# A change to a kernel

A Trainium2 kernel in Tile. Each change is traced through the code before it is run; then its result is given, and at the end why.

## The inputs

From the reference program:

~~~python
kernel_name = 'mk_pixart_seq_d2_seqx_r4_bf32a9'
~~~

The reference program's inputs, by name, type and shape:

~~~text
x: float32 [8, 512, 256]
cond_1024: float32 [8, 256]
ctx_768: float32 [8, 64, 192]
L0_xcond_adaln_w: float32 [2304, 256]
L0_xcond_adaln_b: float32 [2304]
L0_xcond_qn_w: float32 [16]
L0_xcond_qn_b: float32 [16]
L0_xcond_kn_w: float32 [16]
L0_xcond_kn_b: float32 [16]
L0_xcond_ca_in_w: float32 [768, 256]
L0_xcond_ca_in_b: float32 [768]
L0_xcond_ca_out_w: float32 [256, 256]
L0_xcond_ca_out_b: float32 [256]
L0_xcond_cond_w: float32 [256, 192]
L0_xcond_cond_b: float32 [256]
L0_xcond_w1: float32 [1024, 256]
L0_xcond_w3: float32 [1024, 256]
L0_xcond_w2: float32 [256, 1024]
L1_xcond_ln1_w: float32 [256]
L1_xcond_ln1_b: float32 [256]
L1_xcond_g1_w: float32 [256, 256]
L1_xcond_g1_b: float32 [256]
L1_xcond_b1_w: float32 [256, 256]
L1_xcond_b1_b: float32 [256]
L1_xcond_ln2_w: float32 [256]
L1_xcond_ln2_b: float32 [256]
L1_xcond_g2_w: float32 [256, 256]
L1_xcond_g2_b: float32 [256]
L1_xcond_b2_w: float32 [256, 256]
L1_xcond_b2_b: float32 [256]
L1_xcond_sa_wq: float32 [256, 1024]
L1_xcond_sa_wkv: float32 [256, 2048]
L1_xcond_sa_wo: float32 [1024, 256]
L1_xcond_sa_bo: float32 [256]
L1_xcond_ca_lnc_w: float32 [192]
L1_xcond_ca_lnc_b: float32 [192]
L1_xcond_ca_wq: float32 [256, 1024]
L1_xcond_ca_wkv: float32 [192, 2048]
L1_xcond_ca_wo: float32 [1024, 256]
L1_xcond_ca_bo: float32 [256]
L1_xcond_ff_w1: float32 [256, 1024]
L1_xcond_ff_b1: float32 [1024]
L1_xcond_ff_w2: float32 [1024, 256]
L1_xcond_ff_b2: float32 [256]
~~~

## The kernel

This version passes the check below. Parts that the changes do not touch are left out, as marked.

~~~python
from contextlib import ExitStack
import numpy as np
import concourse.bass as bass
import concourse.tile as tile
from concourse import mybir
from concourse.masks import make_identity
from concourse._compat import with_exitstack
F32 = mybir.dt.float32
I32 = mybir.dt.int32
AF = mybir.ActivationFunctionType
ALU = mybir.AluOpType
AX = mybir.AxisListType
ENG = mybir.EngineType
B, N, D, H, T, CD, FF = 8, 512, 256, 16, 64, 192, 1024
P = 128
NT = N // P
# ... lines 17 to 22 stand in the diff
for _name, _w in (("qw", 1), ("qb", 1), ("kw", 1), ("kb", 1), ("bq", 2), ("bk", 2), ("condb", 2),
                  ("ln1w", 2), ("ln1b", 2), ("ln2w", 2), ("ln2b", 2), ("lncw", 2), ("lncb", 2),
                  ("ffb1", 8), ("mask", 8), ("parity", 2)):
# ... lines 26 to 28 left out
_ROWS = {n: (i * D, (i + 1) * D) for i, n in enumerate(("bv", "cab0", "sabo", "cabo", "ffb2"))}
SH_SA, SC_SA, G_SA, SH_CA, SC_CA, G_CA, SH_FF, SC_FF, G_FF = (i * D for i in range(9))
BOUND = 1e18
# ... lines 32 to 61 stand in the diff
    xpool = ctx.enter_context(tc.tile_pool(name="xpool", bufs=1))
    small = ctx.enter_context(tc.tile_pool(name="small", bufs=4))
    dram = ctx.enter_context(tc.tile_pool(name="dram", bufs=2, space=bass.MemoryType.DRAM))
    psum = ctx.enter_context(tc.tile_pool(name="psum", bufs=2, space=bass.MemoryType.PSUM))
    turns, extra = [0], []
    def bank_s():
        return psum.tile([P, 2, 512], F32, tag="S", name="ps_S", bufs=2)
    def bank_o():
        return psum.tile([P, 512], F32, tag="O", name="ps_O", bufs=1)
    def bank_d():
        return psum.tile([P, 512], F32, tag="D", name="ps_D", bufs=1)
    def bank_x():
        turns[0] += 1
        n = turns[0] % (2 + len(extra))
        if n < len(extra):
            return extra[n]()
        return psum.tile([P, 512], F32, tag="X", name="ps_X", bufs=2)
    extra.append(bank_d)
    def mm(o, lhsT, rhs, start=True, stop=True):
        nc.tensor.matmul(o, lhsT, rhs, start=start, stop=stop)
    ident = const.tile([P, P], F32, name="ident")
    make_identity(nc, ident)
# ... lines 84 to 98 left out
        lo, hi = _COLS[name]
        return cols[:, lo:hi]
    def row(name):
        lo, hi = _ROWS[name]
        return rows[:, lo:hi]
    checks = [0]
    def check(src):
        c = checks[0]
        checks[0] += 1
        for i, op in enumerate((ALU.max, ALU.min)):
            nc.vector.tensor_reduce(chk[:, i, c : c + 1], src, AX.X, op)
    xs = [xpool.tile([P, NT, D], F32, name=f"x{b}") for b in range(B)]
    def load_x(b):
        nc.sync.dma_start(xs[b], a["x"][b].rearrange("(t p) d -> p t d", p=P))
    def load_w(name, place, p=P):
        w = wpool.tile([P, 2048], F32, tag=f"w{place}", name=f"w_{name}", bufs=1)
        k = a[name].shape[0] // p
# ... lines 116 to 127 left out
    def rstd_of(var, n, eps):
        r = small.tile([P, 64], F32, tag="rstd", name="rstd")
        nc.vector.tensor_scalar_add(r[:, :n], var, eps)
        nc.gpsimd.tensor_tensor(r[:, :n], r[:, :n], mhalf[:, :n], ALU.pow)
        return r
    def layernorm(dst, src, eps, parts=NT, width=D):
        st = small.tile([P, NT, 6], F32, tag="st", name="st")
        mv = small.tile([P, NT, 2], F32, tag="mv", name="mv")
        for t in range(parts):
            nc.vector.bn_stats(st[:, t, :], src[:, t, :])
            nc.vector.bn_aggr(mv[:, t, :], st[:, t, :])
        r = rstd_of(mv[:, :parts, 1], parts, eps)
        for t in range(parts):
# ... lines 141 to 167 left out
    qk_cols = keep0.tile([P, 2], F32, name="qk_cols")
    modd = dram.tile([B, 9 * D], F32, name="modd")
# ... lines 170 to 175 stand in the diff
    adaw = sp.tile([P, 2, 9 * D], F32, name="adaw")
    scT = sp.tile([P, 2, B], F32, name="scT")
# ... lines 178 to 191 left out
    def load_rest():
        load_k(ctxT, a["ctxT"], 96)
        load_k(condw, a["cond_wT"], 96)
        for j in range(4):
            nc.sync.dma_start(gb[32 * j : 32 * j + B, :], a["gb_b"][:, D * j : D * j + D].to_broadcast([B, D]))
# ... lines 197 to 200 left out
        nc.sync.dma_start(rows, a["rows"].to_broadcast([P, 5 * D]))
# ... lines 202 to 206 left out
    def awake(n):
        ps = bank_o()
        for _ in range(n):
            mm(ps[:, 0:256], ident, chk.rearrange("p i c -> p (i c)"))
# ... lines 211 to 216 left out
    for t in range(NT):
        nc.sync.dma_start(xs[0][:, t, :], a["x"][0][t * P : (t + 1) * P, :])
    nc.vector.memset(mod, 0.0)
# ... lines 220 to 225 stand in the diff
        nc.sync.dma_start(mod[32 * j : 32 * j + B, 0 : 2 * D],
                          a["adaln_b"][:, 2 * D * j : 2 * D * j + 2 * D].to_broadcast([B, 2 * D]))
    nc.sync.dma_start(mod[0:B, 2 * D :], a["adaln_b"][:, 8 * D :].to_broadcast([B, D]))
# ... lines 229 to 233 left out
    nc.vector.tensor_copy(sc0, scT[:, :, 0:1].to_broadcast([P, 2, P]))
# ... lines 235 to 241 left out
        ps = bank_x()
# ... lines 243 to 250 left out
        ps = bank_x()
# ... lines 252 to 257 left out
    def modulation_columns():
        ps = bank_x()
        for c in range(4):
            nc.tensor.transpose(ps[:, c * P : (c + 1) * P], mod[:, c * P : (c + 1) * P], ident)
# ... lines 262 to 268 left out
        ps = bank_x()
# ... lines 270 to 273 left out
        ps = bank_x()
# ... lines 275 to 281 left out
        ps = bank_x()
# ... lines 283 to 293 left out
        ps = bank_x()
# ... lines 295 to 298 left out
    def modulation1_columns():
        ps = bank_x()
        for k in range(2):
            nc.tensor.transpose(ps[:, k * P : (k + 1) * P], gb[:, k * P : (k + 1) * P], ident)
# ... lines 303 to 305 left out
        for (am, bm, lo, w, wb) in ((a1, b1, 0, "ln1w", "ln1b"), (a2, b2, 4, "ln2w", "ln2b")):
# ... lines 307 to 313 left out
    def context1(k):
        ps = bank_x()
        for t in range(4):
            nc.tensor.transpose(ps[:96, t * P : (t + 1) * P], ctx_z[:, t, k * 96 : (k + 1) * 96], ident)
        nc.vector.tensor_scalar(ctxzT[:, k, :], ps[:96, :], col("lncw")[:96, k : k + 1],
                                col("lncb")[:96, k : k + 1], ALU.mult, ALU.add)
    def spread(dst, b, lo, n):
        nc.sync.dma_start(dst, modd[b : b + 1, lo : lo + n].to_broadcast([P, n]))
    def transposed(pool, z, b, am, bm, bufs=2):
        hT = pool.tile([P, 2, N], F32, tag="hT", name="hT", bufs=bufs)
        for k in range(2):
            ps = bank_x()
            for t in range(NT):
                nc.tensor.transpose(ps[:, t * P : (t + 1) * P], z[:, t, k * P : (k + 1) * P], ident)
            nc.scalar.activation(hT[:, k, :], ps, AF.Identity, bias=bm[:, k, b : b + 1], scale=am[:, k, b : b + 1])
        return hT
    def normed_in_pieces(pool, b, eps, take):
# ... lines 331 to 334 left out
        return norm_pieces(rows_, xs[b], eps)
    def normed(pool, b, eps):
        z = pool.tile([P, NT, D], F32, tag="z", name="z", bufs=1)
        layernorm(z, xs[b], eps)
        return z
    def add_row(b, r):
        nc.gpsimd.tensor_tensor(xs[b], xs[b], r[:, None, :].to_broadcast([P, NT, D]), ALU.add)
    def project_tile(ps, j, lhsT, w, nk, t):
        for k in range(nk):
            mm(ps[:, j * D : (j + 1) * D], lhsT(k)[:, t * P : (t + 1) * P], w[:, k, :], k == 0, k == nk - 1)
    def project_out(qp, lhsT, w, nk, take):
        ps = bank_x()
        for j in range(2):
            project_tile(ps, j, lhsT, w, nk, 2 * qp + j)
        take(qp, ps.rearrange("p (j d) -> p j d", j=2))
    def add_to(b):
        def take(qp, ps):
            x = xs[b][:, 2 * qp : 2 * qp + 2, :]
            nc.vector.tensor_tensor(x, ps, x, ALU.add)
        return take
    def add_gated(pool, b, gate):
        def take(qp, ps):
            tmp = pool.tile([P, 2, D], F32, tag="tmp", name="tmp", bufs=1)
            nc.vector.tensor_tensor(tmp, ps, gate[:, None, :].to_broadcast([P, 2, D]), ALU.mult)
            x = xs[b][:, 2 * qp : 2 * qp + 2, :]
            nc.vector.tensor_tensor(x, x, tmp, ALU.add)
        return take
    def flat(d):
        v = d.rearrange({2: "h n -> (h n)", 3: "j e n -> (j e n)"}[len(d.shape)])
        return v.rearrange("(p i) -> p i", p=P)
    blocks = []
    beside = {}
# ... lines 367 to 373 stand in the diff
        def parts(v, c, par):
            hd = slice(8 * c, 8 * c + 8) if par is None else slice(8 * c + par, 8 * c + 8, 2)
# ... lines 376 to 388 stand in the diff
                nc.gpsimd.tensor_tensor(ln, ln, bc[:, None, D : 2 * D].to_broadcast([P, NT, D]), ALU.mult)
                shift = bc[:, 0:D].rearrange("p (h d) -> p h d", d=HD0)
                nc.gpsimd.tensor_tensor(s["hv"], ln.rearrange("p t (h d) -> p t h d", d=HD0),
                                        shift[:, None].to_broadcast([P, NT, H, HD0]), ALU.add)
        def first_modulated(c, par=None):
            lv = parts(s["ln"], c, par)
            n = lv.shape[2]
            hv = s["hv"][:, :, 8 * c : 8 * c + 8] if par is None else s["hv"][:, :, 8 * c + par : 8 * c + 8 : 2]
            sh, sc = (parts(first_mod[:, None, i * D : (i + 1) * D], c, par).to_broadcast([P, NT, n, HD0])
# ... lines 398 to 423 stand in the diff
            (eng or nc.gpsimd).tensor_tensor(z, z, var[:, :, :, None].to_broadcast([P, NT, n, HD0]), ALU.mult)
# ... lines 425 to 433 stand in the diff
            nc.vector.tensor_scalar(k, ps, col("kw"), col("kb"), ALU.mult, ALU.add)
            s[g] = (q, k)
        def block(g, kt):
            c, par = divmod(g, 2)
            pr = {}
            def score():
                q, k = s[g]
                pss = [bank_s() for _ in range(2)]
                for j in range(4):
# ... lines 443 to 449 stand in the diff
                    s["o", g] = bank_o()
                for j in range(4):
                    mm(s["o", g][32 * j : 32 * j + 32, :], s["h"][:, kt, 8 * c + 2 * j + par, :], pr[j // 2][:, j % 2, :],
# ... lines 453 to 481 stand in the diff
                while n in (X0, X1):
                    n += 1
                i = base + n
                blocks[i] = block(g, kt)
# ... lines 486 to 525 stand in the diff
        base = CYCLE * (b + 1)
        def prepare(n):
            if n == 0:
                s["gate"] = gate = wk2.tile([P, D], F32, tag="gate", name="gate", bufs=3)
                spread(gate, b, G_CA, D)
                s["pieces"] = normed_in_pieces(wk2, b, EPS0, lambda z: s.update(z=z))
            s["pieces"][n]()
            if n < 2:
                return
            gate = s["gate"]
            gb = wk2.tile([P, D], F32, tag="gb", name="gb", bufs=1)
            nc.gpsimd.tensor_tensor(gb, gate, row("cab0"), ALU.mult)
            add_row(b, gb)
        def turn():
            s["hT"] = transposed(wk2, s["z"], b, modT[:, 2:4, :], modT[:, 0:2, :])
        def queries(c):
# ... lines 542 to 544 left out
            s[c] = q = wk2.tile([P, N], F32, tag="q0", name="q0", bufs=2)
            nc.vector.tensor_scalar_add(q, ps, col("bq")[:, c : c + 1])
        def block(c):
            def score():
                pss = [bank_s() for _ in range(2)]
                for j in range(4):
# ... lines 551 to 557 stand in the diff
                for j in range(4):
                    mm(o[32 * j : 32 * j + 32, :], vb0[:, b, 4 * c + j, :, :].rearrange("p e d -> p (e d)"),
                       s["p", c, j // 2][:, j % 2, :])
                s["oT", c] = oT = wk2.tile([P, N], F32, tag="oT0", name="oT0")
                nc.scalar.copy(oT, o)
# ... lines 563 to 565 left out
                den = wk2.tile([P, N], F32, tag="den", name="den", bufs=1)
# ... lines 567 to 570 left out
                s["rec", c] = rec = wk2.tile([P, 8 * N // P], F32, tag="rec", name="rec", bufs=2)
                nc.sync.dma_start(rec, flat(dd))
            return Block([score], [value])
        def inverse(c):
            rec = s["rec", c]
            nc.vector.reciprocal(rec, rec)
            s["rb", c] = rb = wk2.tile([P, N], F32, tag="rb", name="rb", bufs=1)
            rd = dram.tile([4, 2, N], F32, tag="rec0", name="rec0")
            nc.sync.dma_start(flat(rd), rec)
            check(rec)
# ... lines 581 to 588 stand in the diff
        for c, n in enumerate((X0, X1)):
            blocks[base + n] = block(c)
            at(base + n + 3, lambda c=c: inverse(c))
            at(base + n + 5, lambda c=c: scaled(c))
        for qp in range(2):
            at(base + CYCLE + 1 + qp, lambda qp=qp: project_out(qp, lambda k: s["oT", k], w_o0, 2,
# ... lines 595 to 601 stand in the diff
                spread(gate, b, G_FF, D)
                s["pieces"] = normed_in_pieces(wk2, b, EPS0, lambda z: s.update(z=z))
            s["pieces"][n]()
        def turn():
            s["hT"] = transposed(wk2, s["z"], b, modT[:, 6:8, :], modT[:, 4:6, :])
        def up(f):
            if f == 0:
                s["hid"] = wk3.tile([P, 8, N], F32, tag="hid", name="hid", bufs=1)
            fs = slice(f * P, (f + 1) * P)
            pss = []
            for w in (w_1, w_3):
                ps = bank_x()
                for k in range(2):
                    mm(ps, w[:, k, fs], s["hT"][:, k, :], k == 0, k == 1)
                pss.append(ps)
            t = wk3.tile([P, N], F32, tag="t", name="t")
            nc.scalar.activation(t, pss[0], AF.Tanh, scale=0.5)
            nc.vector.scalar_tensor_tensor(t, t, 1.0, pss[0], ALU.add, ALU.mult)
            nc.vector.tensor_tensor(s["hid"][:, f, :], pss[1], t, ALU.mult)
        def down(t):
            qp, j = divmod(t, 2)
            if j == 0:
                s["ps"] = bank_x()
# ... lines 625 to 637 stand in the diff
    ctx_pieces = norm_pieces(lambda: ctx_z, ctx_in, EPS1, CD)
    at(-1, load_rest)
    at(-1, lambda: awake(3))
# ... lines 641 to 646 left out
    at(5, lambda: nc.vector.tensor_scalar(bk_even, col("bk"), col("parity")[:, 0:1], 1.0, ALU.mult, ALU.mult))
    at(6, lambda: nc.gpsimd.memset(hs[1][:, :, :, HD0 + 1 : 32], 0.0))
    at(6, lambda: nc.gpsimd.memset(hs[1][:, :, :, HD0 : HD0 + 1], 1.0))
# ... lines 650 to 656 stand in the diff
    at(13, lambda: nc.vector.tensor_copy(c32[:, :, 0:B], cT))
    at(15, modulation1)
# ... lines 659 to 661 left out
    at(3 * CYCLE, modulation1_end)
    k_d = dram.tile([P, NPAIR, B, T], F32, name="k_d", bufs=1)
    v_d = dram.tile([P, NPAIR, B, T], F32, name="v_d", bufs=1)
    def rope_pair(wk, ps, c, sn, shape, dst):
        t1 = wk.tile([P, N], F32, tag="t1", name="t1")
        t2 = wk.tile([P, N], F32, tag="t2", name="t2")
        t1, t2 = (t[:, :].rearrange("p (j n) -> p j n", n=shape[-1]) for t in (t1, t2))
        nc.vector.tensor_tensor(t1, ps, c.to_broadcast(shape), ALU.mult)
        for i in range(2):
            src, d = slice(64 * i, 64 * i + 64), slice(64 - 64 * i, 128 - 64 * i)
            nc.vector.tensor_tensor(t2[d], ps[src], sn[src].to_broadcast([64, *shape[1:]]), ALU.mult)
        nc.gpsimd.tensor_tensor(dst, t1, t2, ALU.add)
    kv1_stack = ExitStack()
    kv1 = {}
    def open_keys1():
        kv1["pool"] = pool = kv1_stack.enter_context(tc.tile_pool(name="kv1", bufs=2))
        kv1["w"] = w = pool.tile([96, 2, H * HD1], F32, name="w_ck", bufs=1)
        load_k(w, a["ca_wk2"], 96)
        for n in ("rope_c", "rope_s2"):
            kv1[n] = t = pool.tile([P, T], F32, name=f"t_{n}", bufs=1)
            nc.sync.dma_start(t, a[n][:, 0:T])
    def keys1(p):
# ... lines 684 to 690 stand in the diff
        nc.sync.dma_start(k_d[:, p], kv1[p].rearrange("p (b t) -> p b t", b=B))
    wk2 = wk3 = w_1 = w_3 = w_2 = None
    wpool = nk = rope_c = rope_s = w_sq = w_sk = w_sv = w_so = ready = None
    def open_cross():
        nonlocal wk2
        sp_stack.close()
        wk2 = l0.enter_context(tc.tile_pool(name="ca0", bufs=2))
        open_keys1()
    def open_ff():
        nonlocal wk3, w_1, w_3, w_2
        kv1_stack.close()
        wk3 = l0.enter_context(tc.tile_pool(name="ff0", bufs=2))
        w_1, w_3, w_2 = (wk3.tile([P, k, n // k], F32, tag=name, name=name, bufs=1)
                         for name, k, n in (("w_1", 2, 2048), ("w_3", 2, 2048), ("w_2", 8, 2048)))
        for w, name in ((w_1, "w1T"), (w_3, "w3T"), (w_2, "w2T")):
            load_k(w, a[name])
    def open_block1():
        nonlocal wpool, nk, rope_c, rope_s, w_sq, w_sk, w_sv, w_so
        sa0.close()
        wpool = ctx.enter_context(tc.tile_pool(name="wpool", bufs=5, side="right"))
        nk = ctx.enter_context(tc.tile_pool(name="nk", bufs=1, side="right"))
# ... lines 712 to 718 left out
        ready = normed(nk, 0, EPS1)
        add_row(0, row("sabo"))
# ... lines 721 to 730 stand in the diff
    at(CYCLE * (B + 1) + 3, first_turn)
    later = []
# ... lines 733 to 735 left out
    for i, fn in later:
        at(i, fn)
    run_blocks(blocks, beside)
# ... lines 739 to 743 left out
    def kv_first():
        w = wpool.tile([P, 2, NPAIR, 2, T], F32, tag="w4", name="kv", bufs=1)
        kvs.append((w[:, 0], w[:, 1]))
# ... lines 747 to 759 left out
        ps = bank_x()
# ... lines 761 to 765 left out
    with tc.tile_pool(name="ph4", bufs=2) as wk:
        NG = H // 4
# ... lines 768 to 770 left out
        def last(slot, fn):
            steps.setdefault(slot, []).append(fn)
        def batch4(b):
            s = {}
            base = 2 * NG * b
# ... lines 776 to 778 left out
            def turn():
                s["hT"] = transposed(nk, s["z"], b, a1, b1, 1)
            def values(half, ts):
# ... lines 782 to 789 left out
            def turned(g, w, tag, pss=None):
                even, odd = pss or (bank_x(), bank_x())
                for e, ps in enumerate((even, odd)):
# ... lines 793 to 805 left out
            def score(g, kt):
# ... lines 807 to 812 left out
                for u in range(2):
                    s["p", g, kt, u] = pr = wk.tile([P, 2, N], F32, tag="p", name="p", bufs=6)
                    nc.scalar.activation(pr, pss[u], AF.Exp, scale=HD1 ** -0.5)
            def value(g, kt):
# ... lines 817 to 832 left out
                if kt == NT - 1:
                    for u in range(2):
                        s["oT", 2 * g + u] = o = wk.tile([P, N], F32, tag="oT", name="oT", bufs=10)
# ... lines 836 to 851 left out
            def inverse(g):
                rec = s["rec", g]
                nc.vector.reciprocal(rec, rec)
                s["inv", g] = d = dram.tile([4, N], F32, tag="rec_d", name="rec_d")
# ... lines 856 to 859 left out
            def inverse_back(g):
                d = s["inv", g]
                for u in range(2):
                    s["rb", g, u] = rb = wk.tile([P, N], F32, tag="rb", name="rb", bufs=3)
                    for e in range(2):
                        queue(g).dma_start(rb[64 * e : 64 * e + 64, :],
                                           d[2 * u + e : 2 * u + e + 1, :].to_broadcast([64, N]))
            def scaled(g, engines=None):
                for u, eng in enumerate(engines or [nc.gpsimd] * 2):
                    o = s["oT", 2 * g + u]
                    eng.tensor_tensor(o, o, s["rb", g, u], ALU.mult)
            def out_tiles(qp):
                project_out(qp, lambda k: s["oT", k], w_so, 8, add_to(b))
            if b:
                last(base - 5, rows_)
                last(base - 3, turn)
                last(base - 3, lambda: queries(0))
                last(base - 2, lambda: values(0, (0, 1)))
                last(base - 2, lambda: keys(0))
                last(base - 1, lambda: values(0, (2, 3)))
# ... lines 880 to 898 left out
        for b, (score, value, sums, inverse, scaled, out_tiles, _) in enumerate(todo):
            base = 2 * NG * b
# ... lines 901 to 943 left out
    with tc.tile_pool(name="ph5", bufs=2) as wk:
        w_f1 = load_w("ff_w1", 1)
        w_f2 = load_w("ff_w2", 3)
        kvs.append(tuple(wk.tile([P, NPAIR, 2, T], F32, name=n, bufs=1) for n in ("kb", "vb")))
# ... lines 948 to 958 left out
        def turn(i):
# ... lines 960 to 1013 left out
        def scaled(b, half):
            s = ss[b]
            for j in range(4):
                p = 4 * half + j
                pr = s["p", p // 2][:, p % 2, :]
# ... lines 1019 to 1023 left out
            project_tile(s["ps"], t % 2, lhsT, w, 8, t)
            if b == B - 1 and w is w_f2 and t > 1:
                x = xs[b][:, t, :]
                nc.vector.tensor_tensor(x, s["ps"][:, (t % 2) * D : (t % 2 + 1) * D], x, ALU.add)
# ... lines 1028 to 1031 left out
        def up(b, ff):
            s = ss[b]
            if ff == 0:
                s["hid"] = wk.tile([P, 8, N], F32, tag="hid", name="hid", bufs=1)
            ps = bank_s()
            for i in range(2):
                f = 2 * ff + i
                for k in range(2):
                    mm(ps[:, i, :], w_f1[:, k, f * P : (f + 1) * P], turned_rows[B + b][:, k, :], k == 0, k == 1)
            for i in range(2):
                f = 2 * ff + i
                nc.scalar.activation(s["hid"][:, f, :], ps[:, i, :], AF.Gelu, bias=col("ffb1")[:, f : f + 1])
        def down(b, t):
            out_tile(b, t, lambda k: ss[b]["hid"][:, k, :], w_f2)
            if b == B - 1 and t > 1:
                nc.sync.dma_start(out[b][P * t : P * t + P], xs[b][:, t, :])
            elif t % 2:
                lo = P * (t - 1)
                nc.sync.dma_start(out[b][lo : lo + 2 * P].rearrange("(t p) d -> p t d", p=P), xs[b][:, t - 1 : t + 1, :])
        def extremes():
            top = small.tile([P, 2], F32, name="top")
# ... lines 1053 to 1108 left out
        def feed_forward():
            good = top = None
            for b in range(B):
# ... lines 1112 to 1123 left out
                if b == 1:
                    top = extremes()
# ... lines 1126 to 1133 left out
        self.scores, self.turns, self.values = scores, turns, values
        self.before, self.after = [], []
def pipeline(items):
    early, late = {}, {}
    for i, it in enumerate(items):
        for lead, fn in it.before:
            early.setdefault(max(i - lead, 0), []).append(fn)
        for lag, fn in it.after:
# ... lines 1142 to 1145 left out
        for fn in early.get(i, []):
# ... lines 1147 to 1154 left out
        for fn in late.get(i, []):
            fn()
        i += 1
def general_path(ctx: ExitStack, tc: tile.TileContext, a: dict, out: bass.AP):
    nc = tc.nc
    const = ctx.enter_context(tc.tile_pool(name="const", bufs=1))
    xpool = ctx.enter_context(tc.tile_pool(name="xpool", bufs=1))
    wpool = ctx.enter_context(tc.tile_pool(name="wpool", bufs=7))
    small = ctx.enter_context(tc.tile_pool(name="small", bufs=4))
    psum = ctx.enter_context(tc.tile_pool(name="psum", bufs=2, space=bass.MemoryType.PSUM))
    def bank(tag, bufs):
        return psum.tile([P, 512], F32, tag=tag, name=f"ps_{tag}", bufs=bufs)
# ... lines 1167 to 1172 left out
    def bank_x():
        return bank("X", 2)
    def mm(o, lhsT, rhs, start=True, stop=True):
        nc.tensor.matmul(o, lhsT, rhs, start=start, stop=stop)
    ident = const.tile([P, P], F32, name="ident")
# ... lines 1178 to 1189 left out
        lo, hi = _COLS[name]
        return cols[:, lo:hi]
    def row(name):
        lo, hi = _ROWS[name]
        return rows[:, lo:hi]
    xs = [xpool.tile([P, NT, D], F32, name=f"x{b}") for b in range(B)]
# ... lines 1196 to 1213 left out
    def layernorm(dst, src, eps, parts=NT, width=D):
# ... lines 1215 to 1231 left out
    with tc.tile_pool(name="setup", bufs=1) as sp:
# ... lines 1233 to 1237 left out
        for lo, hi in ((0, 3 * D), (3 * D, 9 * D)):
# ... lines 1239 to 1276 left out
        for lo in (2, 6):
# ... lines 1278 to 1292 left out
        for (am, bm, lo, w, wb) in ((a1, b1, 0, "ln1w", "ln1b"), (a2, b2, 4, "ln2w", "ln2b")):
# ... lines 1294 to 1312 left out
    w_1, w_3, w_2 = load_w("w1T"), load_w("w3T"), load_w("w2T")
    def spread(dst, b, lo, n):
        ps = bank_x()
        mm(ps[:, :n], selb[:, b, :], mod[:, lo : lo + n])
        nc.scalar.copy(dst, ps[:, :n])
    def softmax_rows(ps, p, den):
        nm = small.tile([P, 1], F32, tag="nm", name="nm")
        nc.vector.tensor_reduce(nm, ps, AX.X, ALU.max, negate=True)
        nc.scalar.activation(p, ps, AF.Exp, bias=nm, accum_out=den)
# ... lines 1322 to 1331 left out
    def turn(p, dst):
        ps = bank_t()
# ... lines 1334 to 1347 left out
        for qp in range(NT // 2):
# ... lines 1349 to 1357 left out
    with tc.tile_pool(name="ph1", bufs=2) as wk:
        items = []
        def batch1(b):
            s = {}
            def norm():
                bc = wk.tile([P, 3 * D], F32, tag="bc", name="bc")
                spread(bc[:, 0 : 2 * D], b, SH_SA, 2 * D)
                spread(bc[:, 2 * D : 3 * D], b, G_SA, D)
                h = wk.tile([P, NT, DX], F32, tag="h", name="h")
                nc.gpsimd.memset(h[:, :, D:DX], 0.0)
                layernorm(h, xs[b], EPS0)
                hx = h[:, :, 0:D]
                nc.gpsimd.tensor_tensor(hx, hx, bc[:, None, D : 2 * D].to_broadcast([P, NT, D]), ALU.mult)
                nc.gpsimd.tensor_tensor(hx, hx, bc[:, None, 0:D].to_broadcast([P, NT, D]), ALU.add)
                z = wk.tile([P, NT, DX], F32, tag="zx", name="zx")
                nc.gpsimd.memset(z[:, :, D:DX], 0.0)
                hv = hx.rearrange("p t (h d) -> p t h d", d=HD0)
                zv = z[:, :, 0:D].rearrange("p t (h d) -> p t h d", d=HD0)
                mean = small.tile([P, NT, H], F32, tag="mean", name="mean", bufs=2)
                nc.vector.tensor_reduce(mean, hv, AX.X, ALU.add)
                nc.vector.tensor_scalar_mul(mean, mean, 1.0 / HD0)
                nc.vector.tensor_tensor(zv, hv, mean[:, :, :, None].to_broadcast([P, NT, H, HD0]), ALU.subtract)
                sq = wk.tile([P, NT, D], F32, tag="tok", name="sq")
                nc.scalar.activation(sq, z[:, :, 0:D], AF.Square)
                var = small.tile([P, NT, H], F32, tag="var", name="var", bufs=2)
                nc.vector.tensor_reduce(var, sq.rearrange("p t (h d) -> p t h d", d=HD0), AX.X, ALU.add)
                nc.vector.tensor_scalar_mul(var, var, 1.0 / HD0)
                r = rstd_of(var.rearrange("p t h -> p (t h)"), NT * H, EPS0)
                rv = r.rearrange("p (t h) -> p t h", t=NT)
                nc.vector.tensor_tensor(zv, zv, rv[:, :, :, None].to_broadcast([P, NT, H, HD0]), ALU.mult)
                s.update(bc=bc, h=h, z=z)
            def queries_keys(g):
                c, par = divmod(g, 2)
                ps = bank_x()
                lo = c * P + par * HD0
                for t in range(NT):
                    nc.tensor.transpose(ps[:, t * P : (t + 1) * P], s["z"][:, t, lo : lo + P], ident)
                q = wk.tile([P, N], F32, tag="q", name="q", bufs=3)
                k = wk.tile([P, N], F32, tag="k", name="k", bufs=3)
                nc.scalar.activation(q, ps, AF.Identity, bias=qk_cols[:, 1:2], scale=qk_cols[:, 0:1])
                nc.vector.tensor_scalar(k, ps, col("kw"), col("kb"), ALU.mult, ALU.add)
                s[g] = (q, k)
            def head(g, j):
                c, par = divmod(g, 2)
# ... lines 1402 to 1428 left out
            def group_end(g):
                oT = wk.tile([P, N], F32, tag="oT", name="oT")
                nc.scalar.copy(oT, s["o", g])
                if g == 0:
                    s["attn"] = wk.tile([P, NT, D], F32, tag="tok", name="attn")
# ... lines 1434 to 1436 left out
            def group_back(g):
                c, par = divmod(g, 2)
                ps = bank_x()
                for t in range(NT):
                    nc.tensor.transpose(ps[:, t * P : (t + 1) * P], s["oT", g][:, t * P : (t + 1) * P], ident)
                o = s["attn"][:, :, c * P : (c + 1) * P].rearrange("p t (j e d) -> p t j e d", j=4, e=2)[:, :, :, par, :]
                i = ps.rearrange("p (t j e) -> p t j e", t=NT, j=4)[:, :, :, 0:HD0]
                nc.vector.tensor_tensor(o, i, s["den", g][:, :, :, None].to_broadcast([P, NT, 4, HD0]), ALU.mult)
                if g == 3:
                    at, x = s["attn"], xs[b]
                    gate = s["bc"][:, None, 2 * D : 3 * D].to_broadcast([P, NT, D])
                    nc.gpsimd.tensor_tensor(at, at, gate, ALU.mult)
                    nc.gpsimd.tensor_tensor(x, x, at, ALU.add)
# ... lines 1450 to 1467 left out
    with tc.tile_pool(name="ph2", bufs=2) as wk:
        items = []
        def batch2(b):
            s = {}
            def prepare():
                gate = wk.tile([P, D], F32, tag="gate", name="gate", bufs=3)
                spread(gate, b, G_CA, D)
                hT = normed_T(wk, xs[b], b, EPS0, modT[:, 2:4, :], modT[:, 0:2, :])
                tsl = slice(b * T, (b + 1) * T)
                for c in range(2):
                    ps = bank_x()
                    for k in range(2):
                        mm(ps, w_q0[:, k, c * P : (c + 1) * P], hT[:, k, :], k == 0, k == 1)
                    q = wk.tile([P, N], F32, tag="q", name="q", bufs=4)
                    nc.vector.tensor_scalar(q, ps, col("bq")[:, c : c + 1], HD0 ** -0.5, ALU.add, ALU.mult)
                    kb = wk.tile([P, 8, T], F32, tag="kb", name="kb", bufs=4)
                    nc.gpsimd.tensor_tensor(kb, kT0[:, None, c, tsl].to_broadcast([P, 8, T]),
                                            col("mask")[:, :, None].to_broadcast([P, 8, T]), ALU.mult)
                    s[c] = (q, kb)
                ps = bank_x()
                for half in range(2):
                    o = ps[half * T : (half + 1) * T, 0:D]
                    for k in range(2):
                        mm(o, kvT[:, k, tsl], wv0[:, k, :], k == 0, False)
                    mm(o, ones[:, :T], row("bv"), False, True)
                vb = wk.tile([P, 8, 2, HD0], F32, tag="vb", name="vb", bufs=3)
                nc.gpsimd.memset(vb, 0.0)
                pv = ps[:, 0:D].rearrange("p (h e d) -> p h e d", e=2, d=HD0)
                for half in range(2):
                    r = slice(half * T, (half + 1) * T)
                    nc.scalar.copy(vb[r, :, half, :], pv[r, :, half, :])
                s.update(gate=gate, vb=vb)
# ... lines 1500 to 1523 left out
            def end(c):
                if c == 0:
                    s["oT"] = wk.tile([P, 2, N], F32, tag="oT", name="oT")
                nc.vector.tensor_copy(s["oT"][:, c, :], s["o", c])
            def add(qp, ps):
                tmp = wk.tile([P, 2, D], F32, tag="tmp", name="tmp")
                nc.vector.tensor_tensor(tmp, ps, s["gate"][:, None, :].to_broadcast([P, 2, D]), ALU.mult)
# ... lines 1531 to 1543 left out
    with tc.tile_pool(name="ph3", bufs=2) as wk:
        def prepare3(b):
            gate = wk.tile([P, D], F32, tag="gate", name="gate")
# ... lines 1547 to 1551 left out
            hid = wk.tile([P, 8, N], F32, tag="hid", name="hid")
# ... lines 1553 to 1564 left out
                tmp = wk.tile([P, 2, D], F32, tag="tmp", name="tmp")
# ... lines 1566 to 1586 left out
        ps = bank_x()
# ... lines 1588 to 1598 left out
    with tc.tile_pool(name="ph4", bufs=2) as wk:
# ... lines 1600 to 1602 left out
            def norm():
                s["hT"] = normed_T(wk, xs[b], b, EPS1, a1, b1)
# ... lines 1605 to 1646 left out
                    s["oT"] = wk.tile([P, 8, N], F32, tag="oT", name="oT", bufs=1)
                nc.vector.tensor_copy(s["oT"][:, p, :], s["o", p])
# ... lines 1649 to 1667 left out
    with tc.tile_pool(name="ph5", bufs=2) as wk:
# ... lines 1669 to 1671 left out
            def norm():
                s["hT"] = normed_T(wk, xs[b], b, EPS1, a1, b1)
# ... lines 1674 to 1717 left out
                        s["oT"] = wk.tile([P, 8, N], F32, tag="oT", name="oT")
# ... lines 1719 to 1734 left out
    with tc.tile_pool(name="ph6", bufs=2) as wk:
# ... lines 1736 to 1738 left out
            hid = wk.tile([P, 8, N], F32, tag="hid", name="hid")
# ... lines 1740 to 1790 left out
        lo, hi = _COLS[name]
# ... lines 1792 to 1806 left out
    inv = (f(1.0) / f(10000.0) ** (np.arange(0, HD1, 2, dtype=f) / f(HD1))).astype(f)
# ... lines 1808 to 1827 left out
~~~

## The check

Each version is built for the chip and then run in the instruction-level simulator with its race detector on. The run must end, and the outputs must be finite and agree with the reference within bounds. A version can fail by a data race, a semaphore race, a deadlock, NaN or inf, wrong values, a read of memory that it has not written, or a refusal by the build. The simulator fills memory that was never written with NaN and refuses most reads of bytes that still belong to an earlier tile. Tile gives a tile its slot at its first write; tiles of one tag take their slots in the order in which the code first writes them, while other ready work may be reordered; a deadlock over slots is found when the kernel is built. The race detector takes semaphore waits and drains, with what follows from them, as order. Queue order serves between TensorE's matmuls and transposes, except in the row-tile case below; on another engine it does not order a compute instruction's write after an earlier compute instruction's read, whatever the distance. It also counts as data races, when nothing orders them, two engines on one PSUM bank and 32-partition quadrant, reads included; two matmuls from different row tiles of one tiling mode into one bank and quadrant; and two Pool instructions in which different Q7 cores both read or both write the same 16 partitions, the cores being counted from each operand's start partition. A wait on an engine's compute instruction covers its earlier compute instructions. Most reads of SBUF or PSUM bytes last written under another tensor's name are refused, padding included.

## Change 1, to the kernel above

~~~diff
--- before.py
+++ after.py
@@ -17,6 +17,7 @@
 EPS0, EPS1 = 1e-6, 1e-5
 HD0, HD1 = D // H, 64
 DX = D + HD0
+DZ = D // 2 + HD0
 NPAIR = H // 2
 _COLS = {}
 _n = 0
@@ -32,30 +33,20 @@
 class Block:
     def __init__(self, scores, values):
         self.scores, self.values = scores, values
-        self.before, self.after = [], []
-def run_blocks(blocks, beside=None):
-    beside = dict(beside or {})
+def run_blocks(blocks, beside):
     for fn in beside.pop(-1, []):
         fn()
-    early, late = {}, {}
-    for i, bl in enumerate(blocks):
-        for lead, fn in bl.before:
-            early.setdefault(max(i - lead, 0), []).append(fn)
-        for lag, fn in bl.after:
-            late.setdefault(i + 1 + lag, []).append(fn)
-    i = 0
-    while i <= len(blocks) or any(k >= i for k in (*late, *beside)):
-        for fn in early.get(i, []):
-            fn()
-        if i < len(blocks):
-            for fn in blocks[i].scores:
+    top = max(len(blocks) + 2, *(k + 3 for k in beside))
+    for i in range(-1, top, 2):
+        for k in (i, i + 1):
+            for fn in blocks[k].scores if 0 <= k < len(blocks) else []:
                 fn()
-        if 1 <= i <= len(blocks):
-            for fn in blocks[i - 1].values:
+            if k == i:
+                for fn in (*beside.get(i - 2, []), *beside.get(i - 1, [])):
+                    fn()
+        for k in (i - 1, i):
+            for fn in blocks[k].values if 0 <= k < len(blocks) else []:
                 fn()
-        for fn in (*late.get(i, []), *beside.get(i, [])):
-            fn()
-        i += 1
 def fast_path(ctx: ExitStack, tc: tile.TileContext, a: dict, out: bass.AP):
     nc = tc.nc
     const = ctx.enter_context(tc.tile_pool(name="const", bufs=1))
@@ -170,6 +161,7 @@
     sa0 = l0.enter_context(ExitStack())
     wk = sa0.enter_context(tc.tile_pool(name="sa0", bufs=2, side="right"))
     hs = [wk.tile([P, NT, H, 32], F32, name=f"h{i}", bufs=1) for i in range(2)]
+    zs = [wk.tile([P, NT, DZ], F32, name=f"z{c}", bufs=1) for c in range(2)]
     sp_stack = ExitStack()
     sp = sp_stack.enter_context(tc.tile_pool(name="setup", bufs=1))
     cT = sp.tile([P, 2, B], F32, name="cT")
@@ -220,6 +212,8 @@
     nc.vector.memset(gb, 0.0)
     nc.gpsimd.memset(hs[0][:, :, :, HD0 + 1 : 32], 0.0)
     nc.gpsimd.memset(hs[0][:, :, :, HD0 : HD0 + 1], 1.0)
+    for z in zs:
+        nc.gpsimd.memset(z, 0.0)
     nc.gpsimd.memset(sc32, 0.0)
     nc.gpsimd.memset(c32, 0.0)
     for j in range(4):
@@ -367,7 +361,7 @@
     def at(i, fn):
         beside.setdefault(max(i, -1), []).append(fn)
     CYCLE = H + 2
-    X0, X1 = 9, 13
+    X0, X1 = 11, 13
     def batch1(b):
         s = {}
         base = CYCLE * b
@@ -376,13 +370,15 @@
             return v.rearrange("p t (h d) -> p t h d", d=HD0)[:, :, hd]
         def norm(n):
             if n == 0:
-                s["bc"] = bc = wk.tile([P, 3 * D], F32, tag="bc", name="bc")
                 s["h"] = hs[b % 2]
                 s["hv"] = s["h"][:, :, :, 0:HD0]
+                s["gate"] = wk.tile([P, D], F32, tag="gate", name="gate")
                 s["ln"] = wk.tile([P, NT, D], F32, tag="ln", name="ln", bufs=1)
                 s["pieces"] = norm_pieces(lambda: s["ln"], xs[b], EPS0)
                 if b:
-                    spread(bc, b, SH_SA, 3 * D)
+                    s["bc"] = bc = wk.tile([P, 2 * D], F32, tag="bc", name="bc", bufs=1)
+                    spread(bc, b, SH_SA, 2 * D)
+                    spread(s["gate"], b, G_SA, D)
             s["pieces"][n]()
             if b and n == 2:
                 ln, bc = s["ln"], s["bc"]
@@ -398,26 +394,27 @@
                       for i in range(2))
             nc.vector.tensor_tensor(lv, lv, sc, ALU.mult)
             nc.vector.tensor_tensor(hv, lv, sh, ALU.add)
-        def head_rows():
-            s["z"] = wk.tile([P, NT, DX], F32, tag="zx", name="zx", bufs=1)
-            nc.gpsimd.memset(s["z"][:, :, D if b else 0 : DX], 0.0)
+        def head_z(c, par):
+            z = zs[c][:, :, 0 : D // 2].rearrange("p t (h d) -> p t h d", d=HD0)
+            return z if par is None else z[:, :, par::2]
         def head_centre(c, par=None):
             hv = s["hv"][:, :, 8 * c : 8 * c + 8] if par is None else s["hv"][:, :, 8 * c + par : 8 * c + 8 : 2]
             sh = [P, NT, hv.shape[2]]
             mean = small.tile(sh, F32, tag=f"mean{sh[2]}", name="mean", bufs=2)
             nc.vector.tensor_reduce(mean, hv, AX.X, ALU.add)
             nc.vector.tensor_scalar_mul(mean, mean, 1.0 / HD0)
-            nc.vector.tensor_tensor(parts(s["z"][:, :, 0:D], c, par), hv,
+            nc.vector.tensor_tensor(head_z(c, par), hv,
                                     mean[:, :, :, None].to_broadcast([*sh, HD0]), ALU.subtract)
+        def head_square(c, par=None):
+            nc.scalar.activation(parts(s["ln"], c, par), head_z(c, par), AF.Square)
         def head_var(c, par=None):
-            sq, z = parts(s["ln"], c, par), parts(s["z"][:, :, 0:D], c, par)
-            sh = [P, NT, z.shape[2]]
-            nc.scalar.activation(sq, z, AF.Square)
+            sq = parts(s["ln"], c, par)
+            sh = [P, NT, sq.shape[2]]
             s["var", c, par] = var = small.tile(sh, F32, tag=f"var{sh[2]}", name="var", bufs=2)
             nc.vector.tensor_reduce(var, sq, AX.X, ALU.add)
             nc.vector.tensor_scalar(var, var, 1.0 / HD0, EPS0, ALU.mult, ALU.add)
         def head_scale(c, par=None, eng=None):
-            var, z = s["var", c, par], parts(s["z"][:, :, 0:D], c, par)
+            var, z = s["var", c, par], head_z(c, par)
             n = z.shape[2]
             half = mhalf[:, 0 : NT * n].rearrange("p (t h) -> p t h", t=NT)
             nc.gpsimd.tensor_tensor(var, var, half, ALU.pow)
@@ -425,9 +422,9 @@
         def queries_keys(g):
             c, par = divmod(g, 2)
             ps = bank_x()
-            lo = c * P + par * HD0
+            lo = par * HD0
             for t in range(NT):
-                nc.tensor.transpose(ps[:, t * P : (t + 1) * P], s["z"][:, t, lo : lo + P], ident)
+                nc.tensor.transpose(ps[:, t * P : (t + 1) * P], zs[c][:, t, lo : lo + P], ident)
             q = wk.tile([P, N], F32, tag="q", name="q", bufs=2)
             k = wk.tile([P, N], F32, tag="k", name="k", bufs=2)
             nc.scalar.activation(q, ps, AF.Identity, bias=qk_cols[:, 1:2], scale=qk_cols[:, 0:1])
@@ -443,7 +440,7 @@
                     r = slice(32 * j, 32 * j + HD0)
                     mm(pss[j // 2][:, j % 2, :], k[r, kt * P : (kt + 1) * P], q[r, :])
                 for u in range(2):
-                    pr[u] = wk.tile([P, 2, N], F32, tag="p", name="p", bufs=4)
+                    pr[u] = wk.tile([P, 2, N], F32, tag="p", name="p", bufs=6)
                     nc.scalar.activation(pr[u], pss[u], AF.Exp, scale=HD0 ** -0.5)
             def value():
                 if kt == 0:
@@ -453,29 +450,26 @@
                        kt == 0, kt == NT - 1)
             return Block([score], [value])
         def group_end(g):
-            oT = wk.tile([P, N], F32, tag="oT", name="oT")
+            oT = wk.tile([P, N], F32, tag="oT", name="oT", bufs=1)
             nc.scalar.copy(oT, s["o", g])
             s["oT", g] = oT
         def group_back(g):
             c, par = divmod(g, 2)
-            if g == 0:
-                s["attn"] = wk.tile([P, NT, D], F32, tag="tok", name="attn", bufs=1)
             ps = bank_x()
             for t in range(NT):
                 nc.tensor.transpose(ps[:, t * P : (t + 1) * P], s["oT", g][:, t * P : (t + 1) * P], ident)
-            o = s["attn"][:, :, c * P : (c + 1) * P].rearrange("p t (j e d) -> p t j e d", j=4, e=2)[:, :, :, par, :]
+            attn = wk.tile([P, NT, 4, HD0], F32, tag="attn", name="attn", bufs=1)
+            x, gate = (v.rearrange("p t (h d) -> p t h d", d=HD0)[:, :, 8 * c + par : 8 * c + 8 : 2]
+                       for v in (xs[b], s["gate"][:, None, :]))
             i = ps.rearrange("p (t j e) -> p t j e", t=NT, j=4)
             inv = small.tile([P, NT, 4], F32, tag="inv", name="inv")
             den = small.tile([P, NT, 4], F32, tag="den", name="den")
             nc.vector.tensor_copy(den, i[:, :, :, HD0])
             nc.vector.reciprocal(inv, den)
-            nc.vector.tensor_tensor(o, i[:, :, :, 0:HD0], inv[:, :, :, None].to_broadcast([P, NT, 4, HD0]), ALU.mult)
+            nc.vector.tensor_tensor(attn, i[:, :, :, 0:HD0], inv[:, :, :, None].to_broadcast([P, NT, 4, HD0]), ALU.mult)
             check(inv.rearrange("p t j -> p (t j)"))
-            if g == 3:
-                at_, x = s["attn"], xs[b]
-                gate = s["bc"][:, None, 2 * D : 3 * D].to_broadcast([P, NT, D])
-                nc.gpsimd.tensor_tensor(at_, at_, gate, ALU.mult)
-                nc.gpsimd.tensor_tensor(x, x, at_, ALU.add)
+            nc.gpsimd.tensor_tensor(attn, attn, gate.to_broadcast([P, NT, 4, HD0]), ALU.mult)
+            nc.gpsimd.tensor_tensor(x, x, attn, ALU.add)
         n = 0
         for g in range(4):
             for kt in range(NT):
@@ -486,40 +480,32 @@
                 if g == 0 and kt == 0:
                     if b == 0:
                         def before():
-                            head_rows()
                             for n in range(3):
                                 norm(n)
                             nc.vector.tensor_copy(qk_cols, cols[:, 0:2])
-                            first_modulated(0, 0)
-                            head_centre(0, 0)
-                            head_var(0, 0)
+                            for fn in (first_modulated, head_centre, head_square, head_var):
+                                fn(0, 0)
                             head_scale(0, 0, nc.vector)
-                        def gate():
-                            spread(s["bc"][:, 2 * D : 3 * D], b, G_SA, D)
                         at(-1, before)
                         at(0, lambda: awake(3))
-                        at(0, lambda: first_modulated(0, 1))
-                        at(0, lambda: head_centre(0, 1))
-                        at(1, lambda: head_var(0, 1))
-                        at(1, lambda: head_scale(0, 1))
+                        for fn in (first_modulated, head_centre, head_square, head_var, head_scale):
+                            at(0, lambda fn=fn: fn(0, 1))
                         at(2, lambda: first_modulated(1))
-                        at(3, lambda: head_centre(1))
-                        at(4, lambda: head_var(1))
-                        at(4, lambda: head_scale(1))
-                        at(5, gate)
+                        at(2, lambda: head_centre(1))
+                        for k, fn in ((3, head_square), (4, head_var), (4, head_scale)):
+                            at(k, lambda fn=fn: fn(1))
+                        at(2, lambda: spread(s["gate"], b, G_SA, D))
                     else:
-                        for m in range(3):
-                            at(i - 11 + m, lambda m=m: norm(m))
-                        at(i - 6, head_rows)
+                        for m, k in enumerate((-15, -14, -13)):
+                            at(i + k, lambda m=m: norm(m))
                         for c in range(2):
-                            at(i - 6, lambda c=c: head_centre(c))
-                            at(i - 5, lambda c=c: head_var(c))
-                            at(i - 4, lambda c=c: head_scale(c))
+                            for k, fn in ((-11, head_centre), (-9, head_square), (-7, head_var), (-7, head_scale)):
+                                at(i + k + 4 * c, lambda c=c, fn=fn: fn(c))
                 if kt == 0:
-                    at(i - 2, lambda g=g: queries_keys(g))
+                    at(i - (2 if i == 4 else 4), lambda g=g: queries_keys(g))
                 if kt == NT - 1:
                     at(i + 1, lambda g=g: group_end(g))
-                    at(i + 2, lambda g=g: group_back(g))
+                    at(i + 2 + (n + 1) % 2, lambda g=g: group_back(g))
                 n += 1
     def batch2(b):
         s = {}
@@ -551,7 +537,7 @@
                     r = slice(32 * j, 32 * j + 32)
                     mm(pss[j // 2][:, j % 2, :], kb0[r, c, b, :, :].rearrange("p e t -> p (e t)"), s[c][r, :])
                 for u in range(2):
-                    s["p", c, u] = p = wk.tile([P, 2, N], F32, tag="p", name="p", bufs=4)
+                    s["p", c, u] = p = wk.tile([P, 2, N], F32, tag="p", name="p", bufs=6)
                     nc.scalar.activation(p, pss[u], AF.Exp, scale=HD0 ** -0.5)
             def value():
                 o = bank_x()
@@ -581,8 +567,8 @@
             nc.sync.dma_start(rb, rd.rearrange("j e n -> (j e) n")[:, None, :].to_broadcast([8, HD0, N]))
         def scaled(c):
             nc.vector.tensor_tensor(s["oT", c], s["oT", c], s["rb", c], ALU.mult)
-        for n in range(3):
-            at(base + 3 + n, lambda n=n: prepare(n))
+        for n, i in enumerate((3, 3, 5)):
+            at(base + i, lambda n=n: prepare(n))
         at(base + 6, turn)
         at(base + 7, lambda: queries(0))
         at(base + 8, lambda: queries(1))
@@ -595,7 +581,7 @@
                                                             add_gated(wk2, b, s["gate"])))
     def batch3(b):
         s = {}
-        base = CYCLE * (b + 2) + (3 if b in (B - 3, B - 2) else -2 if b == B - 1 else 0)
+        base = CYCLE * (b + 2) + {B - 3: 4, B - 2: 3, B - 1: -2}.get(b, 0)
         def prepare(n):
             if n == 0:
                 s["gate"] = gate = wk3.tile([P, D], F32, tag="gate3", name="gate3")
@@ -625,13 +611,14 @@
             project_tile(s["ps"], j, lambda k: s["hid"][:, k, :], w_2, 8, t)
             if j == 1:
                 add_gated(wk2, b, s["gate"])(qp, s["ps"].rearrange("p (j d) -> p j d", j=2))
-        for n, i in enumerate((5, 5, 5) if b == B - 1 else (4, 5, 7)):
-            at(base + i, lambda n=n: prepare(n))
-        later.append((base + 7, turn))
+        places = {B - 2: (3, 3, 5, 6, 9), B - 1: (5, 5, 5, 7, 8)}.get(b, (4, 4, 7, 8, 9))
+        for n in range(3):
+            at(base + places[n], lambda n=n: prepare(n))
+        later.append((base + places[3], turn))
         for f in range(8):
-            at(base + 8 + f, lambda f=f: up(f))
+            at(base + places[4] + f, lambda f=f: up(f))
         for t in range(4):
-            at(base + 16 + t, lambda t=t: down(t))
+            at(base + places[4] + 8 + (t if b > B - 3 else 2 * t), lambda t=t: down(t))
     blocks = [Block([], []) for _ in range(CYCLE * (B + 2))]
     for b in range(B):
         batch1(b)
@@ -650,7 +637,7 @@
     at(7, lambda: keys0(0))
     at(8, lambda: nc.gpsimd.memset(vb0, 0.0))
     at(9, lambda: keys0(1))
-    for t, i in enumerate((10, 11, 14, 15)):
+    for t, i in enumerate((14, 15, 16, 17)):
         at(i, lambda t=t: values0(t))
     for n, i in enumerate((10, 11, 13)):
         at(i, ctx_pieces[n])
@@ -684,7 +671,7 @@
         ps = bank_x()
         for k in range(2):
             mm(ps, kv1["w"][:, k, p * P : (p + 1) * P], ctxzT[:, k, :], k == 0, k == 1)
-        kv1[p] = q = kv1["pool"].tile([P, N], F32, tag="q", name="q", bufs=5)
+        kv1[p] = q = kv1["pool"].tile([P, N], F32, tag="q", name="q", bufs=8)
         rope_pair(kv1["pool"], ps.rearrange("p (j n) -> p j n", j=B), kv1["rope_c"][:, None, :], kv1["rope_s2"][:, None, :],
                   [P, B, T], q.rearrange("p (j n) -> p j n", j=B))
     def store_keys1(p):
@@ -721,10 +708,10 @@
     def first_turn():
         nonlocal ready
         ready = transposed(nk, ready, 0, a1, b1, 1)
-    at(CYCLE, open_cross)
+    at(CYCLE + 1, open_cross)
     for p in range(NPAIR):
-        at(CYCLE + 4 + p, lambda p=p: keys1(p))
-        at(CYCLE + 8 + p, lambda p=p: store_keys1(p))
+        at(CYCLE + 5 + p, lambda p=p: keys1(p))
+        at(CYCLE + 10 + p, lambda p=p: store_keys1(p))
     at(2 * CYCLE, open_ff)
     at(CYCLE * B + X1 + 3, open_block1)
     at(CYCLE * (B + 1) + 1, first_norm)
~~~

### Trace

1. Hunks in order.
   - `DZ = D // 2 + HD0` = 144.
   - `run_blocks` steps in pairs and drops the early and late lists.
   - `zs`: two fixed [P,4,144] tiles in `sa0`, zeroed by `nc.gpsimd.memset(z, 0.0)`.
   - `X0` goes from 9 to 11.
   - batch1: new `gate` tag (2 slots), `bc` shrinks to 2*D with 1 slot, `head_z` and `head_square` appear, the `p` ring goes 4→6, `oT` 2→1, `attn` becomes per group, and positions move.
   - batch2: `p` 4→6, `prepare` at 3, 3, 5.
   - batch3: new bases, `places`, and `down` two apart for b ≤ 5.
   - `values0` moves to 14..17; kv1 `q` 5→8; `open_cross`, `keys1` and `store_keys1` move later.

2. The loop. For odd i the order is scores[i], beside[i-2], beside[i-1], scores[i+1], values[i-1], values[i]. beside[k] runs at i=k+2 for odd k and at i=k+1 for even k. Trip -1 runs only scores[0], after beside[-1] was popped. Trip 1 runs scores 1, beside 0, scores 2, values 0 and 1. `blocks` has 180 entries; the largest key is 160+8+8+3=179, so `top`=182 and the last trip, i=181, runs beside 179. Nothing is lost.

3. Does the `p` ring suffice? When scores[i+1] writes its two tiles, blocks i-1 and i still hold two each: 6 in all, equal to `bufs=6`. The `S` tag frees at its Exp. Closed.

4. Group positions. With slots 11 and 13 skipped, the groups hold 0-3, 4-7, 8,9,10,12 and 14-17. `queries_keys` for g=0 of b=0 is clamped to -1; g=1 of b=0 is at 2 (trip 3, before scores 4). Later ones run at local 0, 4, 10, 14, in trips 1, 5, 11, 15. The `q`/`k` slot for g=2 was g=0's, last read by scores 3; g=3's was g=1's, last read by scores 7. Closed.

5. The `O` bank has one slot. `group_end` is at 4, 8, 13, 18, so trips 5, 9, 15, 19. The next group's first value (blocks 4, 8, 14, 18) is in that same trip, after the beside functions. The last values (3, 7, 12, 17) come in trips 3, 7, 13, 17, earlier. Closed.

6. `oT` with one slot. `group_back` is at `i + 2 + (n + 1) % 2` = 5, 9, 15, 19, in trips 7, 11, 17, 21. The next `group_end` calls are in trips 9, 15, 19, 23. Each read precedes the next write. Closed.

7. Who writes `zs` before the transposes? The memset covers all 144 columns under the same name. par=1 reads columns 16..143, and 128..143 stay zero. Rows 32j..32j+15 are heads 2j+par of half c, matching `8 * c + 2 * j + par`. For b=0, even heads are written before `queries_keys(0)` and odd ones in beside[0], before beside[2].

8. Is `zs` overwritten early? For the next batch, `head_centre(0)` is at local 7 and `head_centre(1)` at 11 (trip 13). Readers are `queries_keys` 0 and 1 (trips -3 and 1), 2 (trip 5) and 3 (trip 11). `head_scale(0)` at local 11 is in trip 13, before trip 15's transpose. Closed.

9. `ln` has one slot. For b=1, `norm(0)` is at 3 while `head_var(1)` of b=0 reads the old `ln` at 4, in the same trip 5 but later in the list. Does piece 0 write `ln`? Those lines are left out; the destination comes through `lambda: s["ln"]`. If it does not, the old reader is listed before the write; it depends on `head_square(1)`, listed earlier. No cycle shows then.

10. Gate and modulation. `spread(s["gate"], b, G_SA, D)` moves from 5 to 2, and b=1's spread from 7 to 3. Is `modd` already written by then? Its writes and lines 641 to 646 are left out, so this stays open. `bc` holds shift at 0 and scale at D, as used. The b+2 gate is first written in trip 23 relative to b, after the last read of b's gate in trip 21.

11. Operands in `group_back`: VectorE takes one PSUM input, `i`, with `inv` in SBUF; the two GpSimd operations touch only `attn`, `xs[b]` and `gate`, all SBUF. All start at partition 0, which closes the different-quadrant hang described in the Trainium skill under VectorE. Multiplying each head's slice by its gate and adding equals the former whole-row sum. `prepare(0)` of batch2 is in trip base+5, after the last slice in trip base+3.

12. batch2. `queries` at base+7 and base+8 both run in trip base+9, before scores base+11. At base+16, `scaled(0)` is registered before `inverse(1)`, so the single `rb` is read before its next write. `scaled(1)` at base+18 precedes `project_out` at base+19.

13. batch3 `hid`. b=5 ends at 130+23=153 and b=6 starts at 156. b=6 ends at 167 and b=7's `up(0)` is at 168, same trip and later. Inputs: batch2(7) adds at 163 and 164, `prepare` for b=7 at 165. Closed.

14. The held `s["ps"]`. `bank_x` cycles through D, X, X. For ordinary b, between `down(0)` at base+17 and `down(1)` at base+19 come one `queries_keys` and one `group_back`: two calls, no collision. For b=6 the pair is 164 and 165. If the left-out loop registers batch2(7) after batch3(6), `project_out` takes one bank at 164, and `first_turn` at 165 takes two before `down(1)`. The third call can name the held D bank.

15. Is that a deadlock? `down(1)` writes a tile that already has its slot and reads `hid` and `w_2`; neither depends on `first_turn`. Its `tmp` follows earlier tiles only. The waiting transpose does not hold back other ready work, so the bank frees. Closed as a delay.

16. Pool closing. `open_cross` is at 19 (trip 21), after `values0` at 17 (trip 19). First `wk2` use is at 21. `store_keys1(7)` at 35 runs just before `open_ff` at 36 in trip 37. `q` with 8 slots holds all eight pairs. `open_block1` at 160 follows batch1(7)'s last read at 145.

17. Space. `sa0` changes by +256 for z, -2048 for bc/gate, -3072 for attn, -2048 for oT and +8192 for p: +1280 B per partition. kv1 grows 6144, but is gone when the larger `ff0` opens. The total cannot be formed from printed lines.

18. Forecast. Every printed ring and order closes. The riskiest new access is the transpose from `zs`, closed by the memset and the positions in step 8. Remaining risks are the unseen `modd` write and 1280 B of growth in `sa0`. A pass is the likeliest result.

Verdict before the run: it passes the check (chance of passing: 73 in 100).

### Result

The version deadlocked.

~~~text
DeadlockException: Deadlock detected!
Tile w_ca_wvp_11159 (needed by I-11160, InstDMACopy from kernel.py::108) is waiting for a slot of tag 'w1' of pool 'wpool' (bufs=1); all of that tag's slots are held by w_sa_wk4_5569.
Tile w_ca_wo_11161 (needed by I-11162, InstDMACopy from kernel.py::108) is waiting for a slot of tag 'w2' of pool 'wpool' (bufs=1); all of that tag's slots are held by w_sa_wv_5571.
Tile w_ca_wq2_11163 (needed by I-11164, InstDMACopy from kernel.py::108) is waiting for a slot of tag 'w0' of pool 'wpool' (bufs=1); all of that tag's slots are held by w_sa_wq4_5567.
Tile rope_s2_11165 (needed by I-11166, InstDMACopy from kernel.py::112) is waiting for a slot of tag 's' of pool 'wpool' (bufs=1); all of that tag's slots are held by rope_s4_5565.
Tile w_ff_w2_11453 (needed by I-11454, InstDMACopy from kernel.py::108) is waiting for a slot of tag 'w3' of pool 'wpool' (bufs=1); all of that tag's slots are held by w_sa_wo_5573.
Tile ps_D_5675 (needed by I-5676, InstMatmult from kernel.py::321) is waiting for a slot of tag 'D' of pool 'psum' (bufs=1); all of that tag's slots are held by ps_D_5651.
If the tiles on a line above must be live at the same time, raise bufs= for their tag or give some of them another tag.
  line 1811, in kernel: with tile.TileContext(nc) as tc:
~~~

## Trying a fix

`ps_D_5675` is the second bank of `first_turn`, waiting for `ps_D_5651`, which is batch 6's `down(0)` bank. Counting confirms it: from 5651, nine numbers for `down(0)`, eight for `project_out`, seven for `hT` and the first half turned. Step 14 foresaw this call; step 15 dismissed it. The new `places` put `down(0)` at 164 and `down(1)` at 165, where `first_turn` is listed first (the loop registering batch 3 is likely in lines 733 to 735). The holder's last users therefore stand behind the waiting transpose, and the result shows they did not pass it. The weight lines follow: phase 4 never ends. A repair must keep `first_turn` outside both pairs, 164/165 and 166/167. Key 166, before `down(2)`, does so and keeps the moved feed-forward. The other printed pairs enclose at most two calls.

~~~diff
--- before.py
+++ after.py
@@ -716,5 +716,5 @@
     at(CYCLE * B + X1 + 3, open_block1)
     at(CYCLE * (B + 1) + 1, first_norm)
-    at(CYCLE * (B + 1) + 3, first_turn)
+    at(CYCLE * (B + 1) + 4, first_turn)
     later = []
     for b in range(B):
~~~

`down(1)` now precedes `first_turn`, so the D bank's last reader comes before the transpose that needs it. `down(1)` takes no bank, so the bank rotation stays as it was, and `down(2)` and `down(3)` remain adjacent. No tile or byte is added. `ready` is still turned before the blocks end. The remaining risk is a fault the deadlock hid, such as the early `modd` read or an order inside left-out lines; a pass is likelier. Chance of passing: 82 in 100.

The patched version passed the check.

The run confirms that moving `first_turn` past `down(1)` ends the deadlock; the patched version was not run on a chip. It cures the fault for the check and keeps the change. Key 166 falls in the same trip as 165. "A repair must keep `first_turn` outside both pairs" is false: closing each bank within one `down` call would also serve. The count for the other pairs leaves out `modulation1_end`, which stands at key 54 inside batch 0's pair 53/55 and whose body is not printed. Why the scheduler did not pass the transpose is untested.

## Why change 1 failed

The deciding rule, from the message and the code: a one-slot tile must not stay open across a later request that the build orders ahead of its last use. Before the change, `base + 16 + t` put this pair at 163 and 164, so it closed before `first_turn` at 165. No printed data edge ties `down(1)` to the transpose; likely the scheduler does not pass the earlier-written, blocked TensorE work here, in this part of the kernel.

On a chip. The build stops while the instructions are being ordered, so no program exists and nothing reaches a chip.

The trace in hindsight. Step 15 went wrong: "The waiting transpose does not hold back other ready work, so the bank frees." Step 14 had reached the right place, but step 15 took it for granted that the scheduler would run `down(1)` ahead of an earlier-written blocked transpose. Finding no data edge did not establish that.

Step 14's condition, on a left-out loop, was needed only for `project_out`. The place of `first_turn` ahead of `down(1)` follows from printed lines: `first_turn` is registered before `later = []`, and `batch3` needs `later`. A comparison with the old `base + 16 + t` would have shown that the shift by one opened the pair across 165. Step 18's "Every printed ring and order closes" repeats the error.

To carry over. When a schedule shift moves the halves of a shared PSUM tile into different steps, list every call to the rotating bank helper between them in registration order. If the rotation returns to a tag whose slots are all still held, forecast a slot deadlock unless the closing work is sure to run first.
